# A change to a kernel

A Trainium2 kernel in raw Bass. Each change is traced through the code before it is run; then its result is given, and at the end why.

## The inputs

From the reference program:

~~~python
kernel_name = 'mk_decoder_preln_d1_seqx_r8_495d3c'
~~~

The reference program's inputs, by name, type and shape:

~~~text
x: float32 [4, 256, 256]
ctx_512: float32 [4, 256, 64]
L0_attn_Wqkv: float32 [768, 256]
L0_attn_Wout: float32 [256, 256]
L0_xattn_Wq: float32 [64, 64]
L0_xattn_Wk: float32 [64, 64]
L0_xattn_gamma_raw: float32 []
L0_ffn_gate_w: float32 [256, 64]
L0_ffn_bias: float32 [64]
L0_ffn_w_gate: float32 [64, 256, 96]
L0_ffn_w_up: float32 [64, 256, 96]
L0_ffn_w_down: float32 [64, 96, 256]
L0_ffn_ws_gate: float32 [256, 96]
L0_ffn_ws_up: float32 [256, 96]
L0_ffn_ws_down: float32 [96, 256]
~~~

## The kernel

This version passes the check below. Parts that the changes do not touch are left out, as marked.

~~~python
from contextlib import ExitStack
import numpy as np
import concourse.bass as bass
from concourse import mybir
F32 = mybir.dt.float32
BF16 = mybir.dt.bfloat16
I32 = mybir.dt.int32
ALU = mybir.AluOpType
ACT = mybir.ActivationFunctionType
AX = mybir.AxisListType.X
P = 128
B, S, E = 4, 256, 256
T = B * S
NT = T // P
TPB = S // P
H, D = 16, 16
# ... lines 17 to 19 left out
NE, KE, FF = 64, 6, 96
NG, KG = 8, 4
# ... lines 22 to 28 left out
GROUPS = ((0, 2), (2, 4), (4, 6), (6, 8))
NG2 = len(GROUPS)
RA = 8
RP = 22
ROW = E + NE
QR = P // 4
LONG, REST = QR, CAP - QR
TPG = 3
NTL = NSM * TPG
TOP = 8 * T
# ... lines 39 to 47 stand in the diff
NQ = TPG
NS = NTL - NQ
WARM_IN, WARM = 10, 12
EPS = 1e-5
NEG = -1e30
TERMS_Q = (0, 0, 0, 1, 1, 2)
TERMS_K = (0, 1, 2, 0, 1, 0)
KT = len(TERMS_Q) * D
HPC = P // D
STEPS = [(step[:-1] if step[0] not in "FGK" else step[0], int(step[-1] if step[0] not in "FGK" else step[1:])) for step in """
    A1a0 X00 X10 A1b0 X20 A1a1 F12 A1c0 A2a0 X21 A1b1 A2b0 F4 A1c1 A2c0 F8 X30 A2d0 MT0 A1a2 A2a1 F4 A1d0 F12 X31 A1b2
    A2b1 A1a3 A1d1 F5 U00 U10 F4 A2c1 F2 U20 U30 A2d1 A1c2 A2a2 U40 R0 F4 A2b2 U50 F1 A2c2 A1d2 A1b3 MS0 F5 A2d2 F7 MT1
# ... lines 60 to 66 stand in the diff
T_UNITS = [("T", 1, 0), ("T", 0, 0), ("T", 0, 1), ("T", 1, 1), ("T", 0, 2), ("T", 0, 3)]
AREAS = {"gen": [], "proj": [], "unit": [], "out": []}
# ... lines 69 to 79 stand in the diff
        AREAS["out"] += [(0, _b - 1), (1, _b - 1)]
    if _st[0] == "U":
        _n = int(_st[1])
        AREAS["unit"] += [(T_UNITS[_n], _b - 1)] * (_b >= 1) + [(S_UNITS[_n], _b)] * (_b < B)
AREAS["unit"] += [("sg", 0), ("sg", 1)]
AREAS["gen"] += [("turned", NG2 - 1), ("slots", 0)]
LOGITS = [("out" if ("D3b", n) in BESIDE else "gen", ("lg", n)) for n in range(NG2)]
def nth(area, name):
    return AREAS[area].index(name)
def decoder_kernel(nc, x, cosT, sinT, ctxT, wxT, wqkvT, woT, gamma, gate_w, bias, w_gu, w_dn, ws_gu, ws_dn, out):
    token_dram = nc.dram_tensor("token_rows", [T + 1, ROW], F32, kind="Internal").ap()
    z_dram = nc.dram_tensor("expert_rows", [T * 8, E], F32, kind="Internal").ap()
    with ExitStack() as ctx:
# ... lines 93 to 96 left out
        def sem(name):
            return ctx.enter_context(nc.semaphore(name))
        res = sb("res", [P, NT, E])
        rows = sb("rows", [P, NT, ROW])
        x3 = rows[:, :, 0:E]
        share = rows[:, :, E:ROW]
        x3T = sb("x3T", [P, 2, T])
        adj = sb("adj", [P, NT, S])
        ring = sb("ring", [P, RA, 2, 2, 2, FF])
        ring_dn = sb("ring_dn", [P, RA, 2, E])
        identf = sb("identf", [P, P])
# ... lines 108 to 120 left out
        mv = sb("mv", [P, 3, TPB, 2])
        st6 = sb("st6", [P, TPB, 6])
        rstd = sb("rstd", [P, 3, TPB])
        srs = sb("srs", [P, TPB])
        gam = sb("gam", [P, 4])
        blank = sb("blank", [P, ROW])
        zero = blank[:, 0:E]
        cexp = sb("cexp", [P, 2])
        shift = sb("shift", [P, 3, TPB])
        grow = sb("grow", [P, TPB])
# ... lines 131 to 146 left out
        AT = "attention"
# ... lines 148 to 159 left out
        wo = cut(AT, 2, E)
        masks, masksT = cut(AT, P, dt=BF16), cut(AT, P, dt=BF16)
        sel = cut(AT, H, dt=BF16)
        late = ring[:, RA - 6:].rearrange("p r e c g f -> p (r e c g f)")[:, 0:H * S].bitcast(BF16).rearrange("p (a h s) -> p a h s", a=2, h=H)
# ... lines 164 to 173 left out
        onT = cut(AT, 2, S)
        rec = cut(AT, TPB, H)
        mix = otok
# ... lines 177 to 228 left out
        unit = pb("unit", [P, 2, 1024])
        proj = pb("proj", [P, 1024])
        gen = pb("gen", [P, 512])
# ... lines 232 to 237 left out
        stack_in = [sem(f"stack_in{b}") for b in range(B)]
        table_out = sem("table_out")
        z_zeroed = sem("z_zeroed")
        ring_in = [sem(f"ring_in{i}") for i in range(RP)]
        gathered = [sem(f"gathered{i}") for i in range(NTL)]
        scattered = [sem(f"scattered{i}") for i in range(NY)]
        z_in = [sem(f"z_in{i}") for i in range(NZ)]
        out_done = [sem(f"out_done{i}") for i in range(NZ)]
        dve_step, act_step, pool_step = sem("dve_step"), sem("act_step"), sem("pool_step")
        full = {a: sem(f"{a}_full") for a in AREAS}
        free = {"gen": sem("gen_free"), "proj": sem("proj_free"), "out": sem("out_free"),
                "unit": [sem("unit_free0"), sem("unit_free1")]}
        ident_ready, pads_ready, const_ready, order_ready, pick_ready, moe_pads = (
            sem(n) for n in ("ident_ready", "pads_ready", "const_ready", "order_ready", "pick_ready", "moe_pads"))
# ... lines 252 to 257 stand in the diff
        x3_ready = sem("x3_ready")
        code_ready, share_ready, slots_ready = sem("code_ready"), sem("share_ready"), sem("slots_ready")
        sh_act = sem("sh_act")
        index_ready, weight_ready = sem("index_ready"), sem("weight_ready")
        xt_full, xt_free, gu_full, act_ready, hid_ready, ht_full, ht_free, y_full, y_free = (
            sem(n) for n in ("xt_full", "xt_free", "gu_full", "act_ready", "hid_ready", "ht_full", "ht_free",
                             "y_full", "y_free"))
        fin_ready, count_ready, hot_ready, last_full = (
            sem(n) for n in ("fin_ready", "count_ready", "hot_ready", "last_full"))
        def filled(eng, area, name):
            eng.wait_ge(full[area], nth(area, name) + 1)
        def emptied(eng, area, name):
            n = nth(area, name)
            if area == "unit":
                eng.wait_ge(free["unit"][n % 2], n // 2 + 1)
            else:
                eng.wait_ge(free[area], n + 1)
        def unit_free(name):
            return free["unit"][nth("unit", name) % 2]
        def unit_at(name):
            return unit[:, nth("unit", name) % 2, :]
        def gate_up_weights(p):
            s = p % RP
            if s < RA:
                return ring[:, s].rearrange("p e c g f -> p e c (g f)")
            return ring2[:, s - RA, 0:8 * FF].rearrange("p (e c n) -> p e c n", e=2, c=2)
# ... lines 284 to 295 stand in the diff
        block = ctx.enter_context(nc.Block())
        @block.sync
        def _(sp):
            xv = x.rearrange("(t p) e -> p t e", p=P)
            sp.dma_start(ctxs[0:DC, :], ctxT).then_inc(ctx_in, 16)
            sp.dma_start(wx[0:DC, :, 0:DC], wxT.rearrange("a k n -> k a n")).then_inc(ctx_in, 16)
            sp.dma_start(res[:, 0:TPB, :], xv[:, 0:TPB, :]).then_inc(x_in[0], 16)
            sp.dma_start(wqkv, wqkvT.rearrange("(c p) n -> p c n", p=P)).then_inc(wqkv_in, 16)
            sp.dma_start(cosb, cosT).then_inc(rope_in, 16)
            sp.dma_start(sinb, sinT).then_inc(rope_in, 16)
            sp.dma_start(gam[:, 0:1], gamma.to_broadcast((P, 1))).then_inc(gamma_in, 16)
            for b in range(1, B):
                sp.dma_start(res[:, TPB * b:TPB * b + TPB, :], xv[:, TPB * b:TPB * b + TPB, :]).then_inc(x_in[b], 16)
            sp.dma_start(wo, woT.rearrange("(c p) n -> p c n", p=P)).then_inc(wo_in, 16)
            sp.dma_start(gatew[:, :, :], gate_w.rearrange("(c p) n -> p c n", p=P)).then_inc(moe_in, 16)
            sp.dma_start(wsgu[:, :, :], ws_gu.rearrange("(c p) n -> p c n", p=P)).then_inc(moe_in, 16)
            sp.dma_start(wsdn[:, :], ws_dn).then_inc(moe_in, 16)
            sp.dma_start(biasb[:, :], bias.to_broadcast((P, NE))).then_inc(moe_in, 16)
            def ring_fill(p):
                sp.dma_start(gate_up_weights(p).rearrange("p e c n -> p (e c n)"), w_gu[p]).then_inc(ring_in[p % RP], 16)
                sp.dma_start(down_weights(p)[0:FF].rearrange("p e n -> p (e n)"), w_dn[p]).then_inc(ring_in[p % RP], 16)
            def stack(b, j):
                sp.wait_ge((part0, part1, part2)[j], b + 1)
                for a, dst, terms in ((0, qst, TERMS_Q), (1, kst, TERMS_K)):
                    src = parts[b % 2][:, j, 2 * a:2 * a + 2, :].rearrange("p c s -> p (c s)")
                    for n, term in enumerate(terms):
# ... lines 322 to 328 stand in the diff
                        filled(sp, "unit", (T_UNITS[-1], b - 3))
                    for j in range(3):
                        stack(b, j)
                    if b == B - 1:
                        sp.wait_ge(zero_ready, 1)
                        sp.dma_start(token_dram[T:T + 1], blank[0:1, :]).then_inc(table_out, 16)
# ... lines 335 to 348 stand in the diff
                ring_fill(p + RP)
            for s in range(NY):
                sp.wait_ge(scattered[s], 16 * len(range(s, NS, NY)))
            zv = z_dram.rearrange("(t p k) n -> t p k n", p=P, k=8)
            ov = out.rearrange("(t p) e -> t p e", p=P)
            def rows_in(i):
                t, cols = PIECES[i]
                sp.dma_start(zin[:, i % NZ, :, cols], zv[t, :, 0:KE, cols]).then_inc(z_in[i % NZ], 16)
            for i in range(NZ):
                rows_in(i)
            for i, (t, cols) in enumerate(PIECES):
                sp.wait_ge(fin_ready, i + 1)
                sp.dma_start(ov[t, :, cols], fin[:, i % NZ, cols]).then_inc(out_done[i % NZ], 16)
# ... lines 362 to 366 left out
        def _(pe):
            mm = nc.tensor.matmul
            def claim(area, name):
                n = nth(area, name)
                if area == "unit":
                    if n >= 2:
                        pe.wait_ge(free["unit"][n % 2], n // 2)
                elif n >= 1:
                    pe.wait_ge(free[area], n)
            def context_projection(m):
                area, name, to = (("proj", ("QT", 0), proj), ("unit", ("KT", 0), unit_at(("KT", 0))))[m]
# ... lines 378 to 384 left out
            def similarity(u):
# ... lines 386 to 388 left out
                to = unit_at(("sim", u))
# ... lines 390 to 418 left out
            def s_unit(b, key):
# ... lines 420 to 422 left out
                for j in range(1024 // n):
                    h = 1024 // n * u + j
                    area = unit_at((key, b))[:, j * n:(j + 1) * n]
# ... lines 426 to 428 left out
            def t_unit(b, key):
# ... lines 430 to 432 left out
                for j in range(1024 // w):
                    h = 1024 // w * u + j
                    area = unit_at((key, b))[:, j * w:(j + 1) * w]
# ... lines 436 to 464 left out
            def units(n):
                def step(b):
# ... lines 467 to 470 left out
                    if b >= 1:
                        t_unit(b - 1, T_UNITS[n])
                    if b < B:
                        s_unit(b, S_UNITS[n])
                    if b >= 1 and n >= 3:
                        pv(b - 1, n - 3)
                return step
            def last_outputs(b):
# ... lines 479 to 490 stand in the diff
                for t in range(TPB):
                    for hg in range(4):
                        last = nc.tensor.transpose(proj[:, (4 * t + hg) * P:(4 * t + hg + 1) * P], oT[:, hg, t * P:(t + 1) * P], identf[:, :])
                last.then_inc(full["proj"], 1)
            def heads_by_dim(b):
                claim("gen", ("onT", b))
                emptied(pe, "proj", ("otok", b))
                for c in range(2):
                    for t in range(TPB):
# ... lines 500 to 515 stand in the diff
                last.then_inc(full["gen"], 1)
            def router(b):
                area, to = LOGITS[b][0], outp if ("D3b", b) in BESIDE else gen
                claim(*LOGITS[b])
                emptied(pe, "gen", ("x3T", b))
                pe.wait_ge(moe_in, 64)
                for t in range(TPB):
                    for c in range(2):
                        g = TPB * b + t
                        last = mm(to[:, t * NE:(t + 1) * NE], x3T[:, c, g * P:(g + 1) * P], gatew[:, c, :], start=(c == 0), stop=(c == 1))
                last.then_inc(full[area], 1)
# ... lines 527 to 533 left out
            def turn_codes(n):
                claim("gen", ("turned", n))
                pe.wait_ge(code_ready, n + 1)
                for t in range(*GROUPS[n]):
                    at, to = NE * (n < NG2 - 1 and t >= HALF), (t - GROUPS[n][0]) * P
                    last = mm(gen[at:at + NE, to:to + P], code[:, t, :], identf[:, :], start=True, stop=True, tile_position=(0, at))
                last.then_inc(full["gen"], 1)
            def slots_by_tile():
                claim("gen", ("slots", 0))
                pe.wait_ge(slots_ready, 2)
                for q in range(4):
                    to = gen[QR * q:QR * q + QR, 0:NTL].rearrange("p (g k) -> p g k", k=TPG)
# ... lines 546 to 631 left out
            for t in range(NT):
                to = tail_area[t][:, 0:E]
# ... lines 634 to 639 left out
        def _(sc):
            steps = [0]
            act_fn = nc.scalar.activation
# ... lines 643 to 649 left out
            def similarity(u):
                of = unit_at(("sim", u))
                for h in range(2):
                    if u == 0 and h == 0:
                        sc.wait_ge(sim_first, 1)
                    else:
                        filled(sc, "unit", ("sim", u))
                    t = 4 * u + TPB * h
                    nc.scalar.copy(simS[:, t:t + TPB, :].rearrange("p t s -> p (t s)"), of[:, TPB * S * h:TPB * S * (h + 1)]).then_inc(sim_ready, 1)
            def gates(u):
                if u == 0:
                    sc.wait_ge(gamma_in, 16)
                    act_fn(gam[:, 1:2], gam[:, 0:1], ACT.Sigmoid).then_inc(gamma_sig, 1)
                act_fn(adj[:, 4 * u:4 * u + 4, :].rearrange("p t s -> p (t s)"), unit_at(("sim", u)), ACT.Sigmoid,
# ... lines 664 to 670 stand in the diff
            def rows_of(b):
                return res[:, TPB * b:TPB * b + TPB, :]
            def norm1(b):
                if b >= 2:
                    filled(sc, "gen", ("xnT", b - 2))
                spread(xn[:, b % 2], rows_of(b), "ln1", b).then_inc(xn_ready, 1)
# ... lines 677 to 687 stand in the diff
                nc.scalar.copy(xnT[:, b % 2].rearrange("p c s -> p (c s)"), gen[:, :]).then_inc(free["gen"], 1)
            def values(b):
                filled(sc, "gen", ("v", b))
                if b == 0:
                    sc.wait_ge(vaug_ready, 1)
                if b >= 3:
                    filled(sc, "out", (1, b - 3))
                nc.scalar.copy(vaug[:, b % 3, :, :, 0:D], gen[:, :].rearrange("p (t h d) -> p t h d", t=TPB, h=H)).then_inc(free["gen"], 1)
            def first_part(b):
                sc.wait_ge(roped, b + 1)
                if b >= 2:
                    sc.wait_ge(stack_in[b - 2], 16 * 2 * len(TERMS_Q))
# ... lines 700 to 734 left out
            def scores(b):
                if b == 0:
                    filled(sc, "gen", ("v", B - 1))
                area, of = LOGITS[b][0], outp if ("D3b", b) in BESIDE else gen
                filled(sc, *LOGITS[b])
                act_fn(score[:, TPB * b:TPB * b + TPB, :], of[:, 0:TPB * NE].rearrange("p (t e) -> p t e", t=TPB), ACT.Sigmoid).then_inc(free[area], 1)
            def copy_codes(n):
                filled(sc, "gen", ("turned", n))
                t0, t1 = GROUPS[n]
                if n == NG2 - 1:
                    ins = act_fn(late_codes[0:NE, LISTED:], gen[0:NE, 0:TPB * P], ACT.Copy, scale=-1.0)
                for at, u0, u1 in ((0, t0, min(t1, HALF)), (NE, max(t0, HALF), t1)) if n < NG2 - 1 else ():
                    if u0 < u1:
                        ins = act_fn(early[at:at + NE, (u0 % HALF) * P:(u0 % HALF + u1 - u0) * P],
                                     gen[at:at + NE, (u0 - t0) * P:(u1 - t0) * P], ACT.Copy, scale=-1.0)
                ins.then_inc(free["gen"], 1)
            def shared_silu(n):
                filled(sc, "unit", ("sg", n))
                act_fn(ssh[0:FF, n * 512:(n + 1) * 512], unit_at(("sg", n))[0:FF, 0:512], ACT.Silu).then_inc(sh_act, 1)
            run = {"X0": lambda b: copy_queries(), "X2": similarity, "X3": gates,
                   "A1a": norm1, "D2": mixing, "N": moe_input, "A1b": norm_dims, "A1d": values, "A2b": first_part, "A2d": second_part, "ME": last_outputs,
                   "D1d": output_dims, "D3a": x3_dims, "D3b": scores, "P": copy_codes, **{f"U{n}": exponentials(n) for n in range(6)}}
            for stage, b in STEPS:
# ... lines 758 to 763 stand in the diff
            for m in range(NB + 3):
                if 0 <= m - 1 < NB:
                    n = m - 1
                    k = len(BUNDLES[n])
                    sc.wait_ge(gu_full, n + 1)
                    if n >= 2:
                        sc.wait_ge(hid_ready, n - 1)
                    gates = unit[:, 1, (n % 2) * 512:(n % 2) * 512 + k * E].rearrange("p (j w) -> p j w", j=k)
                    act_fn(act[:, n % 2, 0:k, :], gates[:, :, 0:FF], ACT.Silu).then_inc(act_ready, 1)
                if 0 <= m - 3 < NB:
                    n = m - 3
                    sc.wait_ge(y_full, n + 1)
                    for j, i in enumerate(BUNDLES[n]):
# ... lines 777 to 782 left out
                        act_fn(y_at(i), proj[:, at:at + E], ACT.Copy, scale=wslot[:, i:i + 1]).then_inc(y_free, 1)
        @block.gpsimd
        def _(gp):
            steps = [0]
            def link(ins):
                steps[0] += 1
                ins.then_inc(pool_step, 1)
                gp.wait_ge(pool_step, steps[0])
            pool = nc.gpsimd
            link(pool.memset(cexp[:, 0:1], -0.5))
            link(pool.memset(identf[:, :], 0.0))
            pool.affine_select(out=identf[:, :], in_=identf[:, :], compare_op=ALU.not_equal, fill=1.0,
                               base=0, pattern=[[-1, P]], channel_multiplier=1).then_inc(ident_ready, 1)
            gp.wait_ge(ident_ready, 1)
# ... lines 797 to 802 stand in the diff
                pool.tensor_scalar(nmean[:, :], mv[:, k, :, 0], -1.0, None, ALU.mult)
                link(pool.tensor_scalar(srs[:, :], mv[:, k, :, 1], EPS, None, ALU.add))
                link(pool.tensor_tensor(rstd[:, k, :], srs[:, :], cexp[:, 0:1].broadcast_to((P, TPB)), ALU.pow))
                if kind == "ln2":
                    link(pool.tensor_scalar(rstd[:, k, :], rstd[:, k, :], gam[:, 2:3], None, ALU.mult))
                    link(pool.tensor_scalar(grow[:, :], rstd[:, k, :], 1.0, None, ALU.add))
                pool.tensor_tensor(shift[:, k, :], nmean[:, :], rstd[:, k, :], ALU.mult).then_inc(norm_ready, 1)
                gp.wait_ge(norm_ready, n + 1)
            def constants():
                link(pool.memset(vaug.rearrange("p a t h d -> p (a t h d)"), 0.0))
                pool.memset(vaug[:, :, :, :, D:D + 1].rearrange("p a t h o -> p (a t h) o"), 1.0).then_inc(vaug_ready, 1)
                gp.wait_ge(vaug_ready, 1)
# ... lines 815 to 823 left out
                for j in range(3):
                    end = pool.affine_select(out=sel, in_=sel, compare_op=ALU.not_equal, fill=1.0, base=-16 * j,
# ... lines 826 to 835 left out
            def moe_constants():
                link(pool.memset(owner[:, :, :], 1.0))
                for k, step, size, first in ((0, QR, QR, 0), (1, QR, QR, P), (2, REST, REST, 0)):
                    of = owner[:, k, :]
# ... lines 840 to 869 left out
            def routing_constants(_):
                filled(gp, "gen", ("v", B - 1))
                gp.wait_ge(stack_in[B - 1], 16 * 2 * len(TERMS_Q))
# ... lines 873 to 877 left out
                pool.memset(cand[:, :, NE:], 3 * NEG).then_inc(pick_ready, 1)
            last_token = gp.to_reg(T)
            last_row = gp.to_reg(T * 8 - 1)
            run = {"V": routing_constants, "A1a": lambda b: inverse_root("ln1", b), "A2a": times_sin, "A2b": rope_sum, "A2c": first_rest, "A2d": third_part,
                   "D1e": lambda b: inverse_root("ln2", b), "D2": lambda b: inverse_root("ln3", b)}
            for stage, b in STEPS:
                if (stage, b) == ("X0", 0):
                    constants()
                if stage in run:
                    run[stage](b)
# ... lines 888 to 894 stand in the diff
                                        in_offset=bass.IndirectOffsetOnAxis(ap=slot_from[:, i:i + 1], axis=0),
                                        bounds_check=last_token, oob_is_err=False).then_inc(gathered[i], 16)
            def scatter(i):
                gp.wait_ge(y_free, i + 1)
                pool.indirect_dma_start(out=z_dram, out_offset=bass.IndirectOffsetOnAxis(ap=slot_row[:, i:i + 1], axis=0),
                                        in_=y_at(i), in_offset=None, bounds_check=last_row,
                                        oob_is_err=False).then_inc(scattered[i % NY], 16)
            gp.wait_ge(index_ready, 1)
            gp.wait_ge(table_out, 16 * (B + 1))
            for i in range(LEAD):
                gather(i)
            gp.wait_ge(z_zeroed, 16 * NT)
# ... lines 907 to 911 left out
        def _(ve):
            steps = [0]
            v = nc.vector
            def mark(ins):
                steps[0] += 1
                ins.then_inc(dve_step, 1)
                return steps[0]
            def need(n):
                ve.wait_ge(dve_step, n)
            def link(ins):
                need(mark(ins))
            def adjacency():
                rounds = (TOPA - 1) // 8
                col = (TOPA - 1) % 8
                for t in range(0, NT, 2):
# ... lines 927 to 940 left out
                    for i in range(2):
                        need(last[i])
                        ins = v.scalar_tensor_tensor(adj[:, t + i, :], simS[:, t + i, :], best[:, i, col:col + 1], adj[:, t + i, :], ALU.is_ge, ALU.mult)
                        if i == 0:
                            end = mark(ins)
# ... lines 946 to 956 left out
            def stats(kind, b, src):
                k = int(kind[2]) - 1
                if NORMS.index((kind, b)):
                    ve.wait_ge(var_ready, NORMS.index((kind, b)))
                ends = [mark(v.bn_stats(st6[:, t, :], src[:, t, :])) for t in range(TPB)]
                if kind == "ln1" and b:
                    ve.wait_ge(xn_ready, b)
                if kind == "ln3" and b:
                    ve.wait_ge(x3_ready, b)
                for t in range(TPB):
                    need(ends[t])
                    ins = v.bn_aggr(mv[:, k, t, :], st6[:, t, :])
                ins.then_inc(var_ready, 1)
# ... lines 970 to 977 left out
            def rows_of(b):
                return res[:, TPB * b:TPB * b + TPB, :]
            def adj_of(b):
                return adj[:, TPB * b:TPB * b + TPB, :]
# ... lines 982 to 984 left out
            def rope_products(b):
# ... lines 986 to 990 left out
                ins = v.stream_shuffle(qks.rearrange("p m s -> p (m s)"), proj[:, :], [i ^ HPC for i in range(32)])
                if b == 0:
                    done = mark(ins)
                else:
                    ins.then_inc(shuffled, 1)
                v.tensor_tensor(qkc, pv, cosb.unsqueeze(1).broadcast_to((P, 4, S)), ALU.mult).then_inc(free["proj"], 1)
# ... lines 997 to 1018 left out
                    v.tensor_copy(nmT, genb[:, 0:S]).then_inc(free["gen"], 1)
            def maxima(i):
                def step(b):
                    if b == B:
                        return
                    key = S_UNITS[i]
                    _, t, u = key
                    n = P * (t + 1)
                    c = 1024 // n
                    filled(ve, "unit", (key, b))
                    v.tensor_reduce(nmax[:, t, c * u:c * u + c], unit_at((key, b)).rearrange("p (h k) -> p h k", k=n), axis=AX,
                                    op=ALU.max, negate=True).then_inc(unit_free((key, b)), 1)
                return step
            def shift_parts(b):
                if b == B:
                    return
                emptied(ve, "unit", (S_UNITS[-1], b))
                emptied(ve, "unit", (S_UNITS[-2], b))
                if b >= 1:
                    filled(ve, "gen", ("mT", b - 1))
                link(v.tensor_copy(nmp[:, :, 0:H], nmax))
                link(v.tensor_tensor(nmr, nmax, nmp[:, :, 0:H], ALU.subtract))
# ... lines 1041 to 1048 stand in the diff
                link(v.reciprocal(rec, ov[:, :, :, D]))
                if b >= 1:
# ... lines 1051 to 1069 stand in the diff
                ts = slice(t0, t1)
                gs = slice(t0 * NG, t1 * NG)
                if n == 0:
                    ve.wait_ge(stack_in[B - 1], 16 * 2 * len(TERMS_Q))
                    filled(ve, "gen", ("v", B - 1))
                    ve.wait_ge(pick_ready, 1)
                emptied(ve, *LOGITS[n])
                done = mark(v.tensor_tensor(sbias[:, ts], score[:, ts], biasb[:, :].unsqueeze(1).broadcast_to((P, nt, NE)), ALU.add))
# ... lines 1078 to 1100 left out
                done = mark(v.tensor_tensor(gsum[:, ts, 0:NG], tg(hi3), tg(lo3), ALU.add))
                yield
                need(done)
                for t in range(t0, t1):
                    done = mark(v.max(gtop[:, t, :], gsum[:, t, 0:NG]))
                    yield
                need(done)
                done = mark(v.tensor_copy(gpick[:, ts, 0:KG], gtop[:, ts, 0:KG]))
                yield
                need(done)
                for t in range(t0, t1):
                    done = mark(v.match_replace(gout[:, t, :], gpick[:, t, :], gsum[:, t, :], -NEG))
                    yield
                need(done)
                done = mark(v.tensor_scalar(gpen[:, ts], gout[:, ts, 0:NG], -NEG / 10, NEG, ALU.is_lt, ALU.mult))
                yield
                need(done)
                done = mark(v.tensor_tensor(cand[:, ts, 0:NE].rearrange("p t (g j) -> p t g j", g=NG),
# ... lines 1119 to 1122 left out
                for t in range(t0, t1):
                    done = mark(v.max(etop[:, t, :], cand[:, t, 0:NE]))
                    yield
                need(done)
                done = mark(v.tensor_copy(epick[:, ts, 0:KE], etop[:, ts, 0:KE]))
                yield
                need(done)
                for t in range(t0, t1):
                    done = mark(v.match_replace(eout[:, t, :], epick[:, t, :], cand[:, t, :], -NEG))
                    yield
                need(done)
                done = mark(v.tensor_scalar(chosen[:, ts], eout[:, ts, 0:NE], -NEG / 10, None, ALU.is_ge))
# ... lines 1135 to 1145 left out
                for t in range(t0, t1):
                    ins = v.scalar_tensor_tensor(code[:, t, :], rank[:, t, :], code0[:, t:t + 1], chosen[:, t, :], ALU.subtract, ALU.mult)
# ... lines 1148 to 1151 left out
                done = mark(v.reciprocal(wsum[:, ts], wsum[:, ts]))
# ... lines 1153 to 1185 left out
                v.tensor_scalar(slot_row[:, :], gen[:, 0:NTL], -1.0, float(TOP), ALU.mult, ALU.add).then_inc(free["gen"], 1)
# ... lines 1187 to 1192 left out
            def route_next(n):
# ... lines 1194 to 1197 left out
            def shared_hidden(n):
                ve.wait_ge(sh_act, n + 1)
                cols = slice(n * 512, (n + 1) * 512)
                v.tensor_tensor(hsh[0:FF, cols], ssh[0:FF, cols], unit_at(("sg", n))[0:FF, 512:1024], ALU.mult).then_inc(unit_free(("sg", n)), 1)
            def slot_weights(g):
                for i in range(TPG * g, TPG * g + TPG):
                    ve.wait_ge(gathered[i], 16)
                own = xg[:, TPG * g:TPG * g + TPG, E + EPG * g:E + EPG * g + EPG]
                need(mark(v.tensor_tensor(wpick, own, owner[:, :, :], ALU.mult)))
                v.reduce_sum(wslot[:, TPG * g:TPG * g + TPG], wpick, axis=AX).then_inc(weight_ready, 1)
                ve.wait_ge(weight_ready, g + 1)
            def one_hot(q):
                if q == 0:
                    ve.wait_ge(count_ready, 1)
                v.tensor_scalar(hot[:, q, :], count, slot_token[:, q:q + 1], None, ALU.is_equal).then_inc(hot_ready, 1)
# ... lines 1213 to 1219 stand in the diff
                if stage == "G":
                    route_some(b)
                if stage == "D1a":
                    while at_tile[0] < TPB * (b + 1):
                        fill(1)
                if stage in run:
                    run[stage](b)
# ... lines 1227 to 1232 left out
            for m in range(NB + 3):
                if m < NB:
# ... lines 1235 to 1241 left out
                    for j, i in enumerate(BUNDLES[m]):
                        src = unit[:, 0, at + j * E:at + (j + 1) * E]
                        if kinds[j] == 2:
                            for u in range(2):
                                half = slice(REST * u, REST * u + REST)
                                ins = v.tensor_copy(xgX[:, (i // TPG) % 2, u].rearrange("p c (q s) -> p (c q) s", q=4)[:, :, half],
                                                    src.rearrange("p (a s) -> p a s", s=QR)[:, :, half])
                        elif 2 in kinds or len(kinds) == 1:
                            ins = v.tensor_copy(xgT[:, m % 2, j].rearrange("p c s -> p (c s)"), src)
                        elif j == 1:
                            ins = v.tensor_copy(xgT[:, m % 2].rearrange("p j c s -> p (j c s)"), unit[:, 0, at:at + 2 * E])
# ... lines 1253 to 1261 left out
                if 0 <= m - 2 < NB:
# ... lines 1263 to 1267 left out
                    for j, i in enumerate(BUNDLES[n]):
                        src = outp[0:FF, j * P:(j + 1) * P]
                        if kinds[j] == 2:
                            for u in range(2):
                                half = slice(REST * u, REST * u + REST)
                                ins = v.tensor_copy(hidX[0:FF, (i // TPG) % 2, u].rearrange("p (q s) -> p q s", s=QR)[:, :, half],
                                                    src.rearrange("p (q s) -> p q s", s=QR)[:, :, half])
                        elif 2 in kinds or len(kinds) == 1:
                            ins = v.tensor_copy(hidT[0:FF, n % 2, j], src)
                        elif j == 1:
                            ins = v.tensor_copy(hidT[0:FF, n % 2].rearrange("p j s -> p (j s)"), outp[0:FF, 0:2 * P])
# ... lines 1279 to 1285 left out
            for i, (t, cols) in enumerate(PIECES):
# ... lines 1287 to 1290 left out
                half = mark(v.tensor_tensor(z[:, 0:3, cols], z[:, 0:3, cols], z[:, 3:6, cols], ALU.add))
# ... lines 1292 to 1304 left out
def kernel(x, ctx_512, L0_attn_Wqkv, L0_attn_Wout, L0_xattn_Wq, L0_xattn_Wk, L0_xattn_gamma_raw, L0_ffn_gate_w, L0_ffn_bias,
# ... lines 1306 to 1314 left out
    ins = {
        "x": a(x).reshape(T, E),
        "cosT": cos, "sinT": sin,
        "ctxT": a(ctx_512).reshape(T, DC).T,
        "wxT": _np.stack([a(L0_xattn_Wq).T, a(L0_xattn_Wk).T]),
        "wqkvT": _np.concatenate([w.reshape(HPC, 2, D, E).transpose(1, 2, 0, 3).reshape(E, E) for w in wqk] + [a(L0_attn_Wqkv)[2 * E:]]).T,
# ... lines 1321 to 1331 left out
    for name, arr in ins.items():
        arr = _np.ascontiguousarray(arr)
        arrays[f"in_{name}"] = arr
        args.append(nc.dram_tensor(f"in_{name}", arr.shape, _mybir.dt.from_np(arr.dtype), kind="ExternalInput").ap())
    args.append(nc.dram_tensor("out_0", (T, E), _mybir.dt.float32, kind="ExternalOutput").ap())
# ... lines 1337 to 1339 left out
~~~

## The check

Each version is built for the chip and then run in the instruction-level simulator with its race detector on. The run must end, and the outputs must be finite and agree with the reference within bounds. A version can fail by a data race, a semaphore race, a deadlock, NaN or inf, wrong values, a read of memory that it has not written, or a refusal by the build. The simulator fills memory that was never written with NaN and refuses most reads of bytes that still belong to an earlier tile.

## Change 1, to the kernel above

~~~diff
--- before.py
+++ after.py
@@ -39,9 +39,9 @@
 BUNDLES = [(0,), (1,)] + [(i, i + 1) for i in range(2, NTL - 2, 2)] + [(NTL - 2,), (NTL - 1,)]
 NB = len(BUNDLES)
 HOME = [n for n, tiles in enumerate(BUNDLES) for _ in tiles]
-NY = 18
+NY = 12
 NZ = 8
-LEAD = 12
+LEAD = 16
 HALF = 3
 LISTED = 2 * CAP
 PIECES = [(t, slice(0, E)) for t in range(NT - 1)] + [(NT - 1, slice(0, E // 2)), (NT - 1, slice(E // 2, E))]
@@ -60,7 +60,7 @@
     F11 A1c3 U01 D1a0 A2a3 U11 ME0 F3 U21 F7 U31 F1 D1a1 U41 F6 U51 F5 MS1 A2b3 A1d3 A2c3 ME1 F1 MT2 F5 D1b0 D1c0 U02 F7
     D1d0 U12 A2d3 D1e0 U22 F5 U32 D20 U42 F1 D1a2 U52 F1 MS2 V0 F1 ME2 MT3 D1b1 F5 D1c1 N0 D3a0 F6 D3b0 G9 U03 D1d1 G7 U13
     F1 D1e1 G7 U23 G4 U33 D21 U43 F1 G5 G2 P0 U53 MS3 G5 N1 D3a1 ME3 MT4 D1b2 F4 D3b1 D1c2 R1 G1 U04 F3 G13 D1d2
-    F1 U14 G2 U24 F3 D1e2 G16 U34 G5 F5 P1 U44 D22 U54 ME4 D1b3 F12 D1c3 D1a3 N2 D3a2 D1d3 R2 D3b2 G10 D1e3 G8 D23 N3 G14 P2 K9 D3a3 D3b3
+    F1 U14 G2 U24 F3 D1e2 G5 U34 D22 G11 F5 P1 U44 N2 F7 U54 D3a2 ME4 D3b2 D1b3 F5 D1c3 D1a3 D1d3 R2 G14 D1e3 G2 D23 N3 G16 D3a3 D3b3 P2
     R3 MS4
 """.split()]
 S_UNITS = [("S", 0, 0), ("S", 0, 1), ("S", 1, 0), ("S", 1, 1), ("S", 1, 2), ("S", 1, 3)]
@@ -69,11 +69,12 @@
 USES = {"A1b": ("gen", "xnT"), "A1d": ("gen", "v"), "D1a": ("gen", "aT"), "D1d": ("gen", "onT"), "D1e": ("gen", "att"),
         "D3a": ("gen", "x3T"), "D3b": ("gen", "lg"), "X0": ("proj", "QT"), "X1": ("unit", "KT"), "X2": ("unit", "sim"), "A1c": ("proj", "qk"), "D1b": ("proj", "otok"),
         "P": ("gen", "turned")}
-BESIDE = (("D3b", B - 2), ("D3b", B - 1))
+BESIDE = (("D3b", B - 1),)
+LATE = B - 2
 NORMS = []
 for _st, _b in STEPS:
     if _st in USES:
-        AREAS["out" if (_st, _b) in BESIDE else USES[_st][0]].append((USES[_st][1], _b))
+        AREAS["out" if (_st, _b) in BESIDE else "unit" if (_st, _b) == ("D1a", B - 1) else "proj" if (_st, _b) == ("D1e", B - 1) else USES[_st][0]].append((USES[_st][1], _b))
     NORMS += {"A1a": [("ln1", _b)], "D1e": [("ln2", _b)], "D2": [("ln3", _b)]}.get(_st, [])
     if _st == "MT" and _b >= 1:
         AREAS["gen"] += [("mT", _b - 1)]
@@ -252,6 +253,8 @@
         zero_ready, ones_ready = sem("zero_ready"), sem("ones_ready")
         gamma_sig, gamma_ready, vaug_ready = sem("gamma_sig"), sem("gamma_ready"), sem("vaug_ready")
         var_ready, norm_ready, spread_ready = sem("var_ready"), sem("norm_ready"), sem("spread_ready")
+        norm_late, x3_last, att_half, mix_scaled = sem("norm_late"), sem("x3_last"), sem("att_half"), sem("mix_scaled")
+        var_late, root_ready = sem("var_late"), sem("root_ready")
         xn_ready, shuffled, sin_done, roped, part0, rest_ready, part1, part2 = (
             sem(n) for n in ("xn_ready", "shuffled", "sin_done", "roped", "part0", "rest_ready", "part1", "part2"))
         shift_ready, sim_first, sim_ready, adj_row = (sem(n) for n in ("shift_ready", "sim_first", "sim_ready", "adj_row"))
@@ -284,12 +287,27 @@
         def down_weights(p):
             s = p % RP
             return ring_dn[:, s] if s < RA else ring2[:, s - RA, 8 * FF:].rearrange("p (e n) -> p e n", e=2)
+        def attention_area(b):
+            return "proj" if b == B - 1 else "gen"
+        def attention_at(b, t):
+            return proj[:, 512 * t:512 * t + E] if b == B - 1 else gen[:, t * E:(t + 1) * E]
         def probs_at(key):
             return prob[:, T_UNITS.index(key), :]
         def y_at(i):
             return ymain[:, i % NY, :] if i % NY < 8 else yrest[:, i % NY - 8, :]
+        def x3_made(eng, b):
+            if b < B - 1:
+                eng.wait_ge(x3_ready, b + 1)
+            else:
+                eng.wait_ge(x3_last, 1)
+        def normed(eng, kind, b):
+            n = NORMS.index((kind, b)) + 1
+            if kind != "ln1" and b >= LATE:
+                eng.wait_ge(norm_late, n - NORMS.index(("ln2", LATE)))
+            else:
+                eng.wait_ge(norm_ready, n)
         def table_rows(eng, b):
-            eng.wait_ge(x3_ready, b + 1)
+            x3_made(eng, b)
             eng.wait_ge(share_ready, b + 1)
             to = token_dram[b * S:(b + 1) * S].rearrange("(t p) w -> p t w", p=P)
             eng.dma_start(to, rows[:, TPB * b:TPB * b + TPB, :]).then_inc(table_out, 16)
@@ -322,7 +340,9 @@
                         if term == j:
                             to = dst[b % 3][n * D:(n + 1) * D].rearrange("p (g c) s -> p g (c s)", c=2)
                             sp.dma_start(to, src).then_inc(stack_in[b], 16)
-            later = {("A2d", 1): range(0, 1), ("A2d", 2): range(1, RA - 6), ("D3a", 1): range(RA - 6, RA + 5), ("D3a", 3): range(RA + 5, RP)}
+            def fills(*pairs):
+                for p in pairs:
+                    ring_fill(p)
             for stage, b in STEPS:
                 if stage == "A2d":
                     if b >= 3:
@@ -335,14 +355,22 @@
                         zv = z_dram.rearrange("(t p k) n -> t p k n", p=P, k=8)
                         for t in range(NT):
                             sp.dma_start(zv[t, :, 0:KE, :], zero[:, :].unsqueeze(1).broadcast_to((P, KE, E))).then_inc(z_zeroed, 16)
-                if (stage, b) == ("D3a", 1):
+                if (stage, b) in (("A2d", 1), ("A2d", 2)):
+                    ring_fill(b - 1)
+                if (stage, b) == ("U5", 2):
+                    filled(sp, "unit", (T_UNITS[-1], 1))
+                    fills(RA, RA + 1, RA + 2)
+                if (stage, b) == ("U5", 3):
                     filled(sp, "unit", (T_UNITS[-1], 2))
+                    fills(*range(RA - 6, RA))
+                if (stage, b) == ("D1b", 3):
+                    filled(sp, "out", (1, 3))
                     sp.wait_ge(adj_row, B)
-                if (stage, b) == ("D3a", B - 1):
-                    filled(sp, "gen", ("att", B - 1))
-                for p in later.get((stage, b), ()):
-                    ring_fill(p)
-                if stage == "P":
+                    fills(RA + 3, RA + 4, *range(RA + 6, RP))
+                if (stage, b) == ("D1e", 3):
+                    filled(sp, "proj", ("att", B - 1))
+                    fills(RA + 5)
+                if stage == "P" and b < LATE:
                     table_rows(sp, b)
             for p in range(NP - RP):
                 sp.wait_ge(y_full, HOME[TPG * (p // PPG) + TPG - 1] + 1)
@@ -479,12 +507,13 @@
                 if b >= 1:
                     pv(b - 1, 3)
             def adjacency_turned(b):
-                claim("gen", ("aT", b))
+                area, to = ("unit", unit_at(("aT", b))) if b == B - 1 else ("gen", gen)
+                claim(area, ("aT", b))
                 pe.wait_ge(adj_row, b + 1)
                 for i in range(TPB):
                     for j in range(TPB):
-                        last = nc.tensor.transpose(gen[:, i * S + j * P:i * S + (j + 1) * P], adj[:, TPB * b + j, i * P:(i + 1) * P], identf[:, :])
-                last.then_inc(full["gen"], 1)
+                        last = nc.tensor.transpose(to[:, i * S + j * P:i * S + (j + 1) * P], adj[:, TPB * b + j, i * P:(i + 1) * P], identf[:, :])
+                last.then_inc(full[area], 1)
             def heads_by_token(b):
                 claim("proj", ("otok", b))
                 emptied(pe, "out", (1, b))
@@ -500,16 +529,19 @@
                         last = nc.tensor.transpose(gen[:, (2 * c + t) * P:(2 * c + t + 1) * P], otok[:, t, c * P:(c + 1) * P], identf[:, :])
                 last.then_inc(full["gen"], 1)
             def project_out(b):
-                claim("gen", ("att", b))
+                claim(attention_area(b), ("att", b))
                 emptied(pe, "gen", ("onT", b))
                 pe.wait_ge(wo_in, 16)
                 for t in range(TPB):
+                    to = attention_at(b, t)
                     for c in range(2):
-                        last = mm(gen[:, t * E:(t + 1) * E], onT[:, c, t * P:(t + 1) * P], wo[:, c, :], start=(c == 0), stop=(c == 1))
-                last.then_inc(full["gen"], 1)
+                        last = mm(to, onT[:, c, t * P:(t + 1) * P], wo[:, c, :], start=(c == 0), stop=(c == 1))
+                    if b == B - 1 and t == 0:
+                        last.then_inc(att_half, 1)
+                last.then_inc(full[attention_area(b)], 1)
             def transpose_x3(b):
                 claim("gen", ("x3T", b))
-                pe.wait_ge(x3_ready, b + 1)
+                x3_made(pe, b)
                 for c in range(2):
                     for t in range(TPB):
                         last = nc.tensor.transpose(gen[:, (2 * c + t) * P:(2 * c + t + 1) * P], x3[:, TPB * b + t, c * P:(c + 1) * P], identf[:, :])
@@ -664,7 +696,7 @@
                        scale=1.0 / (HC * (DC // HC) ** 0.5)).then_inc(unit_free(("sim", u)), 1)
             def spread(dst, src, kind, b):
                 k = int(kind[2]) - 1
-                sc.wait_ge(norm_ready, NORMS.index((kind, b)) + 1)
+                normed(sc, kind, b)
                 for t in range(TPB):
                     ins = act_fn(dst[:, t, :], src[:, t, :], ACT.Identity, bias=shift[:, k, t:t + 1], scale=rstd[:, k, t:t + 1])
                 return ins
@@ -677,11 +709,20 @@
             def mixing(b):
                 if b == 0:
                     sc.wait_ge(gamma_ready, 1)
-                sc.wait_ge(norm_ready, NORMS.index(("ln2", b)) + 1)
+                if b == B - 1:
+                    filled(sc, "gen", ("onT", b))
+                    emptied(sc, "unit", ("aT", b))
+                    sc.wait_ge(spread_ready, b)
+                    for t in range(TPB):
+                        act_fn(mix[:, t, :], adj[:, TPB * b + t, :], ACT.Copy, scale=gam[:, 3:4]).then_inc(mix_scaled, 1)
+                    return
+                normed(sc, "ln2", b)
                 for t in range(TPB):
                     ins = act_fn(mix[:, t, :], adj[:, TPB * b + t, :], ACT.Identity, bias=shift[:, 1, t:t + 1], scale=gam[:, 3:4])
                 ins.then_inc(spread_ready, 1)
             def moe_input(b):
+                if b == B - 1:
+                    return
                 spread(x3[:, TPB * b:TPB * b + TPB, :], rows_of(b), "ln3", b).then_inc(x3_ready, 1)
             def norm_dims(b):
                 filled(sc, "gen", ("xnT", b))
@@ -758,6 +799,7 @@
                 if stage in run:
                     run[stage](b)
             shared_silu(0)
+            table_rows(sc, LATE)
             table_rows(sc, B - 1)
             copy_codes(NG2 - 1)
             shared_silu(1)
@@ -797,6 +839,12 @@
             def inverse_root(kind, b):
                 n = NORMS.index((kind, b))
                 k = int(kind[2]) - 1
+                if kind != "ln1" and b >= LATE:
+                    late = n - NORMS.index(("ln2", LATE))
+                    gp.wait_ge(var_late, late + 1)
+                    gp.wait_ge({"ln2": spread_ready, "ln3": x3_ready}[kind], b)
+                    pool.tensor_tensor(rstd[:, k, :], srs[:, :], cexp[:, 0:1].broadcast_to((P, TPB)), ALU.pow).then_inc(root_ready, 1)
+                    return
                 gp.wait_ge(var_ready, n + 1)
                 if b >= 1:
                     gp.wait_ge({"ln1": xn_ready, "ln2": spread_ready, "ln3": x3_ready}[kind], b)
@@ -888,7 +936,7 @@
             gp.wait_ge(spread_ready, B)
             pool.iota(count, pattern=[[1, T]], base=0, channel_multiplier=0, allow_small_or_imprecise_dtypes=True).then_inc(count_ready, 1)
             link(pool.memset(xgX.rearrange("p g v c s -> p (g v c s)"), 0.0))
-            filled(gp, "gen", ("att", B - 1))
+            filled(gp, "proj", ("att", B - 1))
             pool.memset(hidX, 0.0).then_inc(moe_pads, 1)
             def gather(i):
                 pool.indirect_dma_start(out=xg[:, i, :], out_offset=None, in_=token_dram,
@@ -1041,8 +1089,9 @@
                 link(v.tensor_copy(nmp[:, :, H:2 * H], nmr))
                 v.tensor_tensor(nmp[:, :, 2 * H:3 * H], nmr, nmp[:, :, H:2 * H], ALU.subtract).then_inc(shift_ready, 1)
             def add_transposed(b):
-                filled(ve, "gen", ("aT", b))
-                v.tensor_tensor(adj_of(b), adj_of(b), gen[:, :].rearrange("p (t e) -> p t e", t=TPB), ALU.add).then_inc(free["gen"], 1)
+                area, of, done = ("unit", unit_at(("aT", b))[:, 0:512], unit_free(("aT", b))) if b == B - 1 else ("gen", gen[:, :], free["gen"])
+                filled(ve, area, ("aT", b))
+                v.tensor_tensor(adj_of(b), adj_of(b), of.rearrange("p (t e) -> p t e", t=TPB), ALU.add).then_inc(done, 1)
             def head_average(b):
                 filled(ve, "proj", ("otok", b))
                 ov = proj[:, :].rearrange("p (t h d) -> p t h d", t=TPB, d=32)
@@ -1051,19 +1100,88 @@
                     filled(ve, "gen", ("onT", b - 1))
                 v.tensor_tensor(otok.rearrange("p t (h d) -> p t h d", d=D), ov[:, :, :, 0:D],
                                 rec.unsqueeze(3).broadcast_to((P, TPB, H, D)), ALU.mult).then_inc(free["proj"], 1)
+            def variance_shifted(kind, b):
+                n = NORMS.index((kind, b))
+                k = int(kind[2]) - 1
+                ve.wait_ge(var_ready, n + 1)
+                if (kind, b) == ("ln2", LATE):
+                    ve.wait_ge(norm_ready, n)
+                v.tensor_scalar(srs[:, :], mv[:, k, :, 1], EPS, None, ALU.add).then_inc(var_late, 1)
+            def inverse_root(kind, b):
+                n = NORMS.index((kind, b)) - NORMS.index(("ln2", LATE))
+                k = int(kind[2]) - 1
+                ve.wait_ge(root_ready, n + 1)
+                if kind == "ln3":
+                    ve.wait_ge(x3_ready, b)
+                elif b == LATE:
+                    ve.wait_ge(spread_ready, b)
+                if kind == "ln2":
+                    need(mark(v.tensor_scalar(rstd[:, k, :], rstd[:, k, :], gam[:, 2:3], None, ALU.mult)))
+                    mark(v.tensor_scalar(grow[:, :], rstd[:, k, :], 1.0, None, ALU.add))
+                v.scalar_tensor_tensor(shift[:, k, :], mv[:, k, :, 0], -1.0, rstd[:, k, :], ALU.mult, ALU.mult).then_inc(norm_late, 1)
+                normed(ve, kind, b)
             def attention_residual(b):
-                filled(ve, "gen", ("att", b))
-                v.tensor_tensor(rows_of(b), rows_of(b), gen[:, :].rearrange("p (t e) -> p t e", t=TPB), ALU.add).then_inc(free["gen"], 1)
-                emptied(ve, "gen", ("att", b))
-                stats("ln2", b, rows_of(b))
+                if b < B - 1:
+                    filled(ve, "gen", ("att", b))
+                    v.tensor_tensor(rows_of(b), rows_of(b), gen[:, :].rearrange("p (t e) -> p t e", t=TPB), ALU.add).then_inc(free["gen"], 1)
+                    emptied(ve, "gen", ("att", b))
+                    stats("ln2", b, rows_of(b))
+                else:
+                    ve.wait_ge(var_ready, NORMS.index(("ln2", b)))
+                    ends = []
+                    for t in range(TPB):
+                        if t == 0:
+                            ve.wait_ge(att_half, 1)
+                        else:
+                            filled(ve, "proj", ("att", b))
+                        r = res[:, TPB * b + t, :]
+                        sum_ = v.tensor_tensor(r, r, attention_at(b, t), ALU.add)
+                        if t == 0:
+                            need(mark(sum_))
+                        else:
+                            sum_.then_inc(free["proj"], 1)
+                            emptied(ve, "proj", ("att", b))
+                        ends.append(mark(v.bn_stats(st6[:, t, :], r)))
+                    for t in range(TPB):
+                        need(ends[t])
+                        ins = v.bn_aggr(mv[:, 1, t, :], st6[:, t, :])
+                    ins.then_inc(var_ready, 1)
+                if b >= LATE:
+                    variance_shifted("ln2", b)
             def mixing(b):
-                ve.wait_ge(norm_ready, NORMS.index(("ln2", b)) + 1)
-                ve.wait_ge(spread_ready, b + 1)
+                if b >= LATE:
+                    inverse_root("ln2", b)
+                normed(ve, "ln2", b)
+                if b < B - 1:
+                    ve.wait_ge(spread_ready, b + 1)
+                    for t in range(TPB):
+                        r = res[:, TPB * b + t, :]
+                        end = mark(v.scalar_tensor_tensor(r, r, grow[:, t:t + 1], mix[:, t, :], ALU.mult, ALU.add))
+                    need(end)
+                else:
+                    ends = []
+                    for t in range(TPB):
+                        r = res[:, TPB * b + t, :]
+                        ends.append(mark(v.tensor_scalar(r, r, grow[:, t:t + 1], shift[:, 1, t:t + 1], ALU.mult, ALU.add)))
+                    for t in range(TPB):
+                        r = res[:, TPB * b + t, :]
+                        ve.wait_ge(mix_scaled, t + 1)
+                        need(ends[t])
+                        end = mark(v.tensor_tensor(r, r, mix[:, t, :], ALU.add))
+                    need(end)
+                stats("ln3", b, rows_of(b))
+                if b >= LATE:
+                    variance_shifted("ln3", b)
+            def moe_input(b):
+                if b >= LATE:
+                    inverse_root("ln3", b)
+                if b < B - 1:
+                    return
                 for t in range(TPB):
-                    r = res[:, TPB * b + t, :]
-                    end = mark(v.scalar_tensor_tensor(r, r, grow[:, t:t + 1], mix[:, t, :], ALU.mult, ALU.add))
-                need(end)
-                stats("ln3", b, rows_of(b))
+                    ins = v.tensor_scalar(x3[:, TPB * b + t, :], res[:, TPB * b + t, :], rstd[:, 2, t:t + 1], shift[:, 2, t:t + 1], ALU.mult, ALU.add)
+                    if t < TPB - 1:
+                        mark(ins)
+                ins.then_inc(x3_last, 1)
             def routing(n):
                 t0, t1 = GROUPS[n]
                 nt = t1 - t0
@@ -1213,7 +1331,7 @@
             pads()
             run = {"K": pick_some, "X1": lambda b: copy_keys(), "A1a": norm1_stats, "A2a": rope_products, "A2b": rope_sum, "A2c": first_rest, "A2d": third_part,
                    "MT": shifts_turned, "MS": shift_parts, "D1a": add_transposed, "D1c": head_average, "D1e": attention_residual,
-                   "D2": mixing, "R": route_next, **{f"U{n}": maxima(n) for n in range(6)}}
+                   "D2": mixing, "N": moe_input, "R": route_next, **{f"U{n}": maxima(n) for n in range(6)}}
             for stage, b in STEPS:
                 if stage == "F":
                     fill(b)
~~~

### Trace

1. The hunks, in order.
- Constants: `NY` 18 to 12, `LEAD` 12 to 16 (y slots, `scattered`, gather lead).
- `STEPS`: the last lines are reordered; `D22`, `N2`, `D3a2` move earlier.
- `BESIDE` keeps only `("D3b", 3)`; `LATE` = 2; `("aT", 3)` goes to `unit`, `("att", 3)` to `proj`.
- New semaphores: `norm_late`, `x3_last`, `att_half`, `mix_scaled`, `var_late`, `root_ready`.
- Helpers `attention_area`, `attention_at`, `x3_made`, `normed`; `table_rows` uses `x3_made`.
- SP: ring fills regrouped; `table_rows` on SP only for `b < LATE`.
- PE: `adjacency_turned`, `project_out` follow the new areas; `transpose_x3` uses `x3_made`.
- ACT: `spread` uses `normed`; `mixing(3)` takes a new path and returns; `moe_input(3)` is empty; an extra `table_rows(sc, LATE)`.
- Pool: `inverse_root` does only the power for late norms; the `hidX` wait moves to `proj`.
- DVE: `variance_shifted`, `inverse_root`, split residual and mixing, `moe_input` in `N`.

2. Late norm indices. The late entries in the new `STEPS` are `D1e2`, `D22`, `D1e3`, `D23`, and all `A1a` come earlier, so `n - NORMS.index(("ln2", LATE))` gives 0, 1, 2, 3. On DVE, `var_late` reaches 1 at `D1e2`, 2 at `D22`, 3 at `D1e3`, 4 at `D23`. Pool waits for `late + 1` each time and raises `root_ready` to the same number. DVE waits `root_ready` 1 in `mixing(2)`, 2 in `moe_input(2)` at `N2`, 3 in `mixing(3)`, 4 in `moe_input(3)`. The counts match.

3. Is `srs` overwritten while Pool reads it? DVE writes it in `variance_shifted`. The first write follows `ve.wait_ge(norm_ready, n)`, which covers the older Pool norms. Each later write follows the DVE wait on `root_ready` for the previous late norm: `N2` precedes `D1e3`, and `mixing` calls `inverse_root("ln2", b)` before its `variance_shifted("ln3", b)`. That orders the buffer on both sides.

4. Do `shift` and `rstd` keep their readers? For `("ln2", 2)` DVE waits `spread_ready` 2, so ACT has finished `mixing(1)` before `shift[:, 1]` changes. For b = 3, `mixing(2)` on DVE has waited `spread_ready` 3, and ACT no longer reads `shift[:, 1]`. For ln3, both Pool and DVE wait `x3_ready` >= b, which covers `moe_input(b - 1)` on ACT. `grow` is written before the `shift` instruction whose completion raises `norm_late`; VectorE's queue is strict FIFO in the Trainium skill's PSUM page, and `normed(ve, kind, b)` waits on that later instruction.

5. The split of `att` over `proj`. `attention_at(3, 0)` is columns 0 to 255 and `attention_at(3, 1)` is columns 512 to 767 of a 1024-column fp32 tile, bytes 0 and 2048, thus different banks if `proj` is bank-aligned. The Trainium skill's PSUM page makes a bank and quadrant the unit of a collision, so DVE reading the first half on `att_half` while PE writes the second is sound. `free["proj"]` is raised once for the use, by t = 1.

6. `("aT", 3)` in `unit`. PE writes `to[:, i * S + j * P : ...]`, columns 0 to 511, one bank. DVE reads `unit_at(("aT", b))[:, 0:512]` after `filled` and raises `unit_free`. `D1a3` stands after `U54`, so it precedes the two `sg` entries. How the left-out expert code handles the changed parity of `sg` is not visible; the printed `shared_silu` and `shared_hidden` use `unit_at`.

7. The new ACT `mixing(3)`. It waits `filled(sc, "gen", ("onT", 3))`, so PE has read `otok`, which `mix` aliases. It waits `emptied(sc, "unit", ("aT", 3))`, so `adj` is final, and `spread_ready` 3. It then issues two instructions with `.then_inc(mix_scaled, 1)` and executes `return`. The DVE side waits `mix_scaled` t + 1, giving 1 and 2. Those numbers fit.

8. Which waits went with the skipped `ins.then_inc(spread_ready, 1)`? The printed increments of `spread_ready` are only this line in ACT `mixing`. Before the change it ran for b = 0, 1, 2, 3, reaching 4. After it, b = 0, 1, 2 increment it, and b = 3 returns above it. Final value: 3.
Printed waits: DVE `mixing` waits b + 1 only under `b < B - 1`, at most 3. DVE `inverse_root` waits 2. ACT waits 3. Pool's `inverse_root` for ln2 waits b, at most 3. One more stands as a context line in the Pool hunk, after its stage loop:
`gp.wait_ge(spread_ready, B)`
With B = 4 this asks for 4.

9. Could anything else supply the fourth increment? Pool's own `inverse_root("ln2", b)` asks for b = the number of earlier `mixing` calls, and DVE's `mixing(b)` asks for b + 1, so the semaphore counts one per block. A second source would break those meanings. The left-out lines cannot be inspected, but no printed line raises it elsewhere, and `mix_scaled` replaces it for b = 3.

10. What follows from the stopped Pool queue? Behind that wait stand `pool.iota(count, ...)` with `count_ready`, the `xgX` memset, the `hidX` memset with `moe_pads`, and every `gather(i)`. `one_hot(0)` on DVE has `ve.wait_ge(count_ready, 1)`, and `slot_weights` waits `gathered[i]`. Neither arrives. PE and ACT in the expert loop then starve, and SP stays at its `y_full` waits. No engine can release Pool.

11. Remaining places. `table_out` counts 1 zero row, two SP tables and two ACT tables: 16 * 5 = `16 * (B + 1)`. `x3_last` rises once, on the last tile of `moe_input(3)`, and `x3_made` waits 1. `y_at` with `NY` 12 uses `yrest` slots 0 to 3, within the old range. The new SP fills cover 0, 1, 8 to 10, 2 to 7, 11, 12, 14 to 21, then 13: all 22 once.

12. Weighing. The late norms, the split residual and the tables close on printed lines. The wait `gp.wait_ge(spread_ready, B)` is short by one on every schedule, since ACT's b = 3 path never increments `spread_ready`. No race was found ahead of it. The forecast is that Pool stops after its stage loop and the run never ends.

Verdict before the run: it deadlocks (chance of passing: 4 in 100).

### Result

The version deadlocked.

~~~text
DeadlockException: Deadlock detected!
simulate(): machine quiescent with 20 timeline(s) still parked — deadlock:
  core 0 I-1501: parked on SemWait { wait: SyncWait { sync_type: semaphore, id: 138, ant_name: Some("gathered0"), wait_mode: sem_ge_imm, wait_value: Some(16), wait_reg: None }, receive_overhead_ns: 29 }
  core 0 I-194: parked on SemWait { wait: SyncWait { sync_type: semaphore, id: 248, ant_name: Some("y_full"), wait_mode: sem_ge_imm, wait_value: Some(3), wait_reg: None }, receive_overhead_ns: 0 }
  core 0 I-2390: parked on SemWait { wait: SyncWait { sync_type: semaphore, id: 243, ant_name: Some("gu_full"), wait_mode: sem_ge_imm, wait_value: Some(1), wait_reg: None }, receive_overhead_ns: 8 }
  core 0 I-2706: parked on SemWait { wait: SyncWait { sync_type: semaphore, id: 215, ant_name: Some("spread_ready"), wait_mode: sem_ge_imm, wait_value: Some(4), wait_reg: None }, receive_overhead_ns: 35 }
[cut]
~~~

## Trying a fix

Steps 8 to 10 of the trace found this fault: `spread_ready`, wait value 4, is Pool's `gp.wait_ge(spread_ready, B)`, left at 3. The printed waits for `gathered0` at 16, `gu_full` at 1 and `y_full` at 3 follow from it. The remaining message is cut.

~~~diff
--- before.py
+++ after.py
@@ -934,5 +934,5 @@
                 if stage in run:
                     run[stage](b)
-            gp.wait_ge(spread_ready, B)
+            gp.wait_ge(mix_scaled, TPB)
             pool.iota(count, pattern=[[1, T]], base=0, channel_multiplier=0, allow_small_or_imprecise_dtypes=True).then_inc(count_ready, 1)
             link(pool.memset(xgX.rearrange("p g v c s -> p (g v c s)"), 0.0))
~~~

ACT raises `mix_scaled` once for each of the `TPB` tiles, so the new wait reaches 2 and again covers the last mixing. Pool's own D2 stage has waited for `var_late` 4, after DVE read `mix`, so no cycle arises. The risk lies in what the stop hid: the expert loop with `NY` 12 and `LEAD` 16, the regrouped ring fills, and left-out waits on `x3_ready` or `norm_ready`. These look sound where printed. Chance of passing: 83 in 100.

The patched version passed the check.

The run confirms that the short count was the fault and that no second one stood behind it in the simulator; the patched version was not run on a chip. The patch cures the fault and gives up no overlap: Pool's last D2 stage waits for `var_late` 4, which DVE raises after its `mix_scaled` waits. Deleting the `spread_ready` wait would thus have been another repair by the printed order; no run tested that.

## Why change 1 failed

A `wait_ge` needs increments that add up to at least its value; the rule comes from the code. Before the change ACT's `mixing` ended in `ins.then_inc(spread_ready, 1)` for every block, which kept the Pool wait reachable.

A chip would hang too; the Trainium skill's page on debugging hangs names unsatisfiable semaphore waits as a usual cause of kernel hangs. That hang was not run.

The trace in hindsight. The verdict of a deadlock was right, by the real cause. Step 8 decided it, and its count holds. Step 9 rested on left-out lines when it excluded another source; the parked wait settles that doubt.

Step 5 assumed that `proj` is bank-aligned, and step 6 left the parity of `sg` open. Step 4 took completion of `grow` from a strict FIFO queue, which the cited page states for the queue and not for completion order. The patched version shares those lines and passed the simulator, which settles nothing about the chip for them.

To carry over. When a changed branch returns before a semaphore's increment or otherwise skips it, recount that semaphore's final value against every wait on it, on all engines, including waits in lines the change does not touch.
